# A change to a kernel

A Trainium2 kernel in raw Bass. Each change is traced through the code before it is run; then its result is given, and at the end why.

## The inputs

From the reference program:

~~~python
kernel_name = 'mk_sandwich_d2_jaxref_r8_40e147'
~~~

The reference program's inputs, by name, type and shape:

~~~text
L0_attn_x: float32 [2, 1024, 128]
L0_attn_w: float32 [128]
L0_attn_u: float32 [128]
L0_attn_rk: float32 [128]
L0_attn_rv: float32 [128]
L0_attn_rr: float32 [128]
L0_attn_crk: float32 [128]
L0_attn_crr: float32 [128]
L0_attn_Wk: float32 [128, 128]
L0_attn_Wv: float32 [128, 128]
L0_attn_Wr: float32 [128, 128]
L0_attn_Wck: float32 [512, 128]
L0_attn_Wcv: float32 [128, 512]
L0_attn_Wcr: float32 [128, 128]
L0_attn_ln1_g: float32 [128]
L0_attn_ln1_b: float32 [128]
L0_attn_ln2_g: float32 [128]
L0_attn_ln2_b: float32 [128]
L0_ffn_wf: float32 [128, 128]
L0_ffn_uf: float32 [128, 128]
L0_ffn_bf: float32 [128]
L0_ffn_wi: float32 [128, 128]
L0_ffn_ui: float32 [128, 128]
L0_ffn_bi: float32 [128]
L0_ffn_wc: float32 [128, 128]
L0_ffn_uc: float32 [128, 128]
L0_ffn_bc: float32 [128]
L0_ffn_wo: float32 [128, 128]
L0_ffn_uo: float32 [128, 128]
L0_ffn_bo: float32 [128]
L0_ffn_in_c: float32 [128]
L1_attn_Wq: float32 [128, 128]
L1_attn_bq: float32 [128]
L1_attn_Wk: float32 [128, 128]
L1_attn_bk: float32 [128]
L1_attn_Wv: float32 [128, 128]
L1_attn_bv: float32 [128]
L1_attn_Wo: float32 [128, 128]
L1_attn_bo: float32 [128]
L1_ffn_w_router: float32 [8, 128]
L1_ffn_w_gate: float32 [8, 352, 128]
L1_ffn_w_up: float32 [8, 352, 128]
L1_ffn_w_down: float32 [8, 128, 352]
~~~

## The kernel

This version passes the check below. Parts that the changes do not touch are left out, as marked.

~~~python
from contextlib import ExitStack
import concourse.bass as bass
from concourse import mybir
ALU = mybir.AluOpType
ACT = mybir.ActivationFunctionType
AXX = mybir.AxisListType.X
F32 = mybir.dt.float32
BF16 = mybir.dt.bfloat16
I32 = mybir.dt.int32
U32 = mybir.dt.uint32
B, T, C = 2, 1024, 128
P = 128
NT = B * T // P
TB = T // P
CH = 512
NCH = B * T // CH
QPB = T // CH
TPC = CH // P
H, D = 16, 8
HG = 4
NG = H // HG
E, FI = 8, 352
# ... lines 23 to 26 left out
SCALE = float(D) ** -0.5
# ... lines 28 to 31 left out
        "bq", "bqr", "bk", "bkr"]
ROWS = ["bo", "bv", "bao"]
Q_PART = (0, 0, 0, 1, 1, 2)
# ... lines 35 to 43 stand in the diff
NX = 8
LAG = 6
MROW = 96
def sandwich_kernel(nc, x_in, wt_in, vec_in, rows_in, cos_in, sin_in, wg_in, wu_in, wd_in, wrt_in, out):
    ctx = ExitStack()
    with ctx:
        def sb(name, shape, dt=F32):
            return ctx.enter_context(nc.sbuf_tensor(name, shape, dt))
        sems = {}
        def S(name):
            if name not in sems:
                sems[name] = ctx.enter_context(nc.semaphore(name))
            return sems[name]
        X = sb("X", [P, NT, C])
        XN = sb("XN", [P, NT, C])
        TM = sb("TM", [P, NT, C])
        CT = sb("CT", [P, B * T])
        XS = sb("XS", [P, B, T + 1])
# ... lines 62 to 72 left out
        WRT = sb("WRT", [P, E])
# ... lines 74 to 81 left out
        ARENA = sb("ARENA", [P, 96 * 256])
        ps01 = [ctx.enter_context(nc.psum_tensor(f"bank{i}", [P, CH], F32)) for i in range(2)]
        PSP = [ctx.enter_context(nc.psum_tensor(f"banks{2 + 2 * i}", [P, 2 * CH], F32)) for i in range(2)]
        ps67 = [ctx.enter_context(nc.psum_tensor(f"bank{6 + i}", [P, CH], F32)) for i in range(2)]
        PS = [p[:, :] for p in PSP]
        bank = [ps01[0][:, :], ps01[1][:, :], PSP[0][:, 0:CH], PSP[0][:, CH:], PSP[1][:, 0:CH], PSP[1][:, CH:],
                ps67[0][:, :], ps67[1][:, :]]
        def blk(name):
            k = BLOCKS.index(name)
            return WT[:, k * P:(k + 1) * P]
        def vec(name):
            k = VECS.index(name)
            return VEC[:, k:k + 1]
        def row(name):
            k = ROWS.index(name)
            return ROW[:, k * P:(k + 1) * P]
        ident = blk("ident")
        def arena(kib, n, dt=F32):
            v = ARENA[:, kib * 256:kib * 256 + n]
            return v
        Kc = [arena(0 + 4 * b, T) for b in range(B)]
        Vc = [arena(8 + 4 * b, T) for b in range(B)]
        SR = [arena(16 + 4 * b, T) for b in range(B)]
# ... lines 105 to 109 left out
        AA = [arena(68 + 5 * b, T + 1) for b in range(B)]
# ... lines 111 to 115 left out
        FG = [arena(0 + 2 * k, CH) for k in range(4)]
        IGT = [arena(8 + 2 * k, CH) for k in range(4)]
        GG = [arena(16 + 2 * k, CH) for k in range(4)]
# ... lines 119 to 140 stand in the diff
        HB = [arena(4 + 2 * k, FIP) for k in range(2)]
        HT = [arena(8 + 2 * k, FIP) for k in range(2)]
        XG = [ARENA[:, (12 * 256 + k * P):(12 * 256 + (k + 1) * P)] for k in range(NX)]
        YG = [ARENA[:, (17 * 256 + k * P):(17 * 256 + (k + 1) * P)] for k in range(NX)]
        XC = [ARENA[:, (16 * 256 + k * P):(16 * 256 + (k + 1) * P)] for k in range(2)]
        LOH = arena(20, 2 * NT * P).rearrange("p (n q) -> p n q", q=P)
        HOH = arena(46, 2 * NT * NSP).rearrange("p (n t) -> p n t", t=NSP)
        HVAL = arena(36, 2 * NT * 2 * NSP).rearrange("p (n t) -> p n t", t=2 * NSP)
        YK = [arena(52 + 8 * k, B * T // 2 * 2).rearrange("p (i c) -> p i c", c=C) for k in range(2)]
        LG = arena(84, NT * E).rearrange("p (i e) -> p i e", e=E)
# ... lines 151 to 156 left out
        TOT = arena(74, NT * E).rearrange("p (e i) -> p e i", i=NT)
# ... lines 158 to 166 left out
        PAIR, EMPTY, SLOTW = small[6:9]
        EXT = small[9]
        GIX = sb("GIX", [P, NSP], U32)
        SIX = sb("SIX", [P, NSP], U32)
# ... lines 171 to 193 stand in the diff
                self.eng, self.sem, self.n = eng, S(name), 0
            def __call__(self, ins):
                ins.then_inc(self.sem, 1)
                self.n += 1
            def sync(self):
                self.eng.wait_ge(self.sem, self.n)
        @block.sync
        def _(sp):
            xv = x_in.rearrange("b (i p) c -> b p i c", p=P)
            n0 = BLOCKS.index("wf") * P
            sp.dma_start(X[:, 0:TB, :], xv[0]).then_inc(S("x_loaded0"), 16)
            sp.dma_start(VEC[:, :], vec_in).then_inc(S("vec_loaded"), 16)
            sp.dma_start(WT[:, 0:n0], wt_in[:, 0:n0]).then_inc(S("w1_loaded"), 16)
            sp.dma_start(X[:, TB:NT, :], xv[1]).then_inc(S("x_loaded1"), 16)
            sp.dma_start(WT[:, n0:], wt_in[:, n0:]).then_inc(S("w2_loaded"), 16)
            sp.dma_start(ROW[:, :], rows_in).then_inc(S("w2_loaded"), 16)
            sp.dma_start(COS[:, :], cos_in).then_inc(S("rope_loaded"), 16)
            sp.dma_start(SIN[:, :], sin_in).then_inc(S("rope_loaded"), 16)
            sp.dma_start(WG[:, :, :], wg_in).then_inc(S("moe_loaded"), 16)
# ... lines 213 to 253 stand in the diff
                sp.wait_ge(S(f"m_in_ready{b}"), 1)
                sp.dma_start(xd[:, b * TB:(b + 1) * TB, :], TM[:, b * TB:(b + 1) * TB, :]).then_inc(S("m_stored"), 16)
            for k in range(NX):
                sp.wait_ge(S(f"written{k}"), 16 * len(range(k, NS, NX)))
            yd = YD[0:NPAIR, :].rearrange("(k i p) c -> k p i c", k=2, p=P)
            for b in range(B):
                ts = slice(b * TB, (b + 1) * TB)
                for k in range(2):
                    sp.dma_start(YK[k][:, ts, :], yd[k][:, ts, :]).then_inc(S(f"y_loaded{b}"), 16)
            ov = out.rearrange("b (i p) c -> b p i c", p=P)
            for b in range(B):
                sp.wait_ge(S(f"x_done{b}"), 1)
# ... lines 266 to 268 left out
        def _(pool):
            st = Steps(pool, "pool_steps")
            st(pool.memset(XS[:, :, 0:1], 0.0))
            for b in range(B):
                st(pool.memset(MM[b][:, 0:1], NEG))
                st(pool.memset(SS[b][:, 0:1], 1.0))
                last = pool.memset(AA[b][:, 0:1], 0.0)
# ... lines 276 to 289 left out
            pool.tensor_scalar(WMB[:, 4 * P:8 * P], WT[:, 4 * P:8 * P], OMV[:, 4:5], None,
                               ALU.mult).then_inc(S("mix_scaled"), 1)
            pool.wait_ge(S("w1_loaded"), 16)
            pool.tensor_copy(IDB[:, :], ident).then_inc(S("ident_bf16"), 1)
            pool.wait_ge(S("kc_ready"), 4 * NCH)
            st(pool.memset(ARENA[:, 64 * 256:96 * 256], 0.0))
            st.sync()
            pool.memset(KS[MROW:MROW + 3, :, :, :], 1.0).then_inc(S("stacks_cleared"), 1)
            pool.wait_ge(S("stacks_cleared"), 1)
            pool.wait_ge(S("h_filled"), NCH)
# ... lines 300 to 305 stand in the diff
                if s < NS:
                    if s >= NX:
                        pool.wait_ge(S("x_turned"), s - NX + 1)
# ... lines 309 to 316 left out
        def _(dve):
# ... lines 318 to 350 left out
            def tm(i):
# ... lines 352 to 354 left out
            def add_ln(b, src, nxt):
                tiles = range(b * TB, (b + 1) * TB)
                stats(tiles, src)
                rsqrt(RS, var_of(tiles), tiles)
                scaled(tiles, tm, src, RS)
                st.sync()
                ins = dve.tensor_tensor(X[:, tiles[0]:tiles[-1] + 1, :], X[:, tiles[0]:tiles[-1] + 1, :],
                                        TM[:, tiles[0]:tiles[-1] + 1, :], ALU.add)
                if nxt is None:
                    ins.then_inc(S(f"x_done{b}"), 1)
                    return
                st(ins)
                st.sync()
                stats(tiles, xt)
                rsqrt(RS, var_of(tiles), tiles)
                scaled(tiles, tm, xt, RS, nxt)
# ... lines 371 to 459 left out
            for t in range(B):
                for q in range(QPB):
# ... lines 462 to 465 left out
                    if t == 0:
                        st.sync()
                        dve.scalar_tensor_tensor(out=new, in0=FG[k], scalar=vec("in_c"), in1=IGT[k], op0=ALU.mult,
                                                 op1=ALU.add).then_inc(S("cell_ready"), 1)
                    else:
                        st(dve.tensor_tensor(FG[k], FG[k], CST[0][:, q * CH:(q + 1) * CH], ALU.mult))
                        st.sync()
                        dve.tensor_tensor(new, FG[k], IGT[k], ALU.add).then_inc(S("cell_ready"), 1)
            for b in range(B):
                dve.wait_ge(S("h_ready"), QPB * (b + 1))
                add_ln(b, lambda i: HH[:, i, :], f"a_in_ready{b}")
            dve.wait_ge(S("rope_loaded"), 32)
            for c in range(NCH):
                cs = slice(c % QPB * CH, (c % QPB + 1) * CH)
# ... lines 480 to 549 stand in the diff
                st.sync()
                for i in range(b * TB, (b + 1) * TB):
                    st(dve.max_index(TIX[:, i, :], TOP[:, i, :], LG[:, i, :]))
# ... lines 553 to 557 left out
                for k in range(2):
                    st(dve.tensor_tensor(CHO[:, k, ts, :], blk("iota")[:, 0:E].unsqueeze(1).to_broadcast([P, TB, E]),
                                         TIF[:, k, ts].unsqueeze(2).to_broadcast([P, TB, E]), ALU.is_equal))
                st.sync()
# ... lines 562 to 568 stand in the diff
                st(dve.tensor_scalar(W12[:, 0, ts], W12[:, 1, ts], 1.0, None, ALU.add))
            st.sync()
            st(dve.tensor_tensor_scan(CUM.rearrange("p e i -> p (e i)"), blk("ones"), TOT.rearrange("p e i -> p (e i)"),
# ... lines 572 to 583 left out
            st(dve.tensor_tensor_scan(TEC, blk("ones")[:, 0:E], TE, 0.0, ALU.mult, ALU.add))
# ... lines 585 to 590 left out
            st(dve.tensor_tensor(CUM, CUM, OFF.unsqueeze(2).to_broadcast([P, E, NT]), ALU.add))
            st(dve.tensor_tensor(EXC, blk("iota")[:, 0:NSP].unsqueeze(2).to_broadcast([P, NSP, E]),
# ... lines 593 to 599 stand in the diff
                                 BASE.unsqueeze(1).to_broadcast([P, 2, NT, E]), ALU.mult))
            st(dve.tensor_scalar(EXI[:, :], EXT, float(E - 1), None, ALU.min))
# ... lines 602 to 621 left out
            for k in range(4):
# ... lines 623 to 625 left out
                dve.tensor_tensor(LOH[:, ns, :], blk("iota").unsqueeze(1).to_broadcast([P, NT // 2, P]),
                                  LOF[:, ns].unsqueeze(2).to_broadcast([P, NT // 2, P]), ALU.is_equal)\
                   .then_inc(S("onehots_ready"), 1)
# ... lines 629 to 636 stand in the diff
            st(dve.tensor_tensor(EXT, EMPTY, PAIR, ALU.add))
            st(dve.tensor_tensor(EMPTY, EMPTY, blk("slots")[:, 0:NSP], ALU.mult))
# ... lines 639 to 659 left out
            for b in range(B):
                ts = slice(b * TB, (b + 1) * TB)
# ... lines 662 to 666 left out
        def _(act):
# ... lines 668 to 674 left out
            for n in range(12):
                b, kind, q = n // 6, n % 6 // 2, n % 2
                act.wait_ge(S("kvr_filled"), n + 1)
                dst = (Kc, Vc, SR)[kind][b][:, q * CH:(q + 1) * CH]
# ... lines 679 to 712 left out
            for b in range(B):
# ... lines 714 to 718 left out
                for q in range(QPB):
                    for g in range(3):
                        n = 6 * b + 3 * q + g
                        act.wait_ge(S("gates_filled"), n + 1)
                        dst = (FG, IGT, GG)[g][QPB * b + q]
                        bias = GB0[:, g:g + 1] if b == 0 else vec(("bf", "bi", "bc")[g])
                        act.activation(dst, bank[4 + n % 4][:, :], ACT.Tanh if g == 2 else ACT.Sigmoid, bias=bias)\
                           .then_inc(S("gates_done"), 1)
            for c in range(NCH):
# ... lines 728 to 775 stand in the diff
                act.activation(W12[:, 1, ts], W12[:, 1, ts], ACT.Exp).then_inc(S("gap_exp"), 1)
            for s in range(NS + 2):
# ... lines 778 to 788 left out
                if s >= 2:
# ... lines 790 to 793 left out
                    act.activation(YG[t % NX], bank[6 + t % 2][:, 0:P], ACT.Identity,
                                   scale=SLOTW[:, t:t + 1]).then_inc(S("tile_scaled"), 1)
        @block.tensor
        def _(pe):
            def transposes(src, c, dst, sem):
                for j in range(TPC):
                    ins = pe.transpose(dst[:, j * P:(j + 1) * P], src(c * TPC + j), ident)
                ins.then_inc(S(sem), 1)
            def tm(i):
# ... lines 803 to 832 left out
            def kc_in(c):
# ... lines 834 to 850 left out
                for i in range(TPC):
                    o = bank[6 + c % 2][:, i * P:(i + 1) * P]
                    at = q * CH + i * P
# ... lines 854 to 896 left out
            for c in range(NCH):
                q = c % QPB
                pe.wait_ge(S("cell_ready"), QPB + q + 1)
                for i in range(TPC):
                    o = bank[c][:, i * P:(i + 1) * P]
                    at = q * CH + i * P
                    pe.matmul(o, blk("row0"), row("bo"), start=True, stop=False)
# ... lines 904 to 1025 stand in the diff
                if t >= 2:
                    pe.wait_ge(S("silu_done"), t - 1)
                pe.transpose(bank[t % 2][:, FIP:], XG[t % NX], ident).then_inc(S("x_turned"), 1)
# ... lines 1029 to 1061 left out
_N_OUT = (B, T, C)
def _laid_out(f):
# ... lines 1064 to 1066 left out
    turn = (np.arange(C) // D) * D + (np.arange(C) % D + D // 2) % D
# ... lines 1068 to 1080 left out
    part, pair = np.arange(P)[:, None], np.arange(2 * NT)[None]
# ... lines 1082 to 1097 left out
    for j in range(NF):
        part = down[:, :, j * C:(j + 1) * C]
# ... lines 1100 to 1112 left out
def kernel(**inputs):
# ... lines 1114 to 1118 left out
    for name, a in _laid_out(inputs).items():
        a = np.ascontiguousarray(a)
        arrays[f"in_{name}"] = a
        args.append(nc.dram_tensor(f"in_{name}", a.shape, mybir.dt.from_np(a.dtype), kind="ExternalInput").ap())
    args.append(nc.dram_tensor("out_x", _N_OUT, F32, kind="ExternalOutput").ap())
# ... lines 1124 to 1126 left out
~~~

## The check

Each version is built for the chip and then run in the instruction-level simulator with its race detector on. The run must end, and the outputs must be finite and agree with the reference within bounds. A version can fail by a data race, a semaphore race, a deadlock, NaN or inf, wrong values, a read of memory that it has not written, or a refusal by the build. The simulator fills memory that was never written with NaN and refuses most reads of bytes that still belong to an earlier tile. The race detector takes semaphore waits and drains, with what follows from them, as order. Queue order serves between TensorE's matmuls and transposes, except in the row-tile case below; on another engine it does not order a compute instruction's write after an earlier compute instruction's read, whatever the distance. It also counts as data races, when nothing orders them, two engines on one PSUM bank and 32-partition quadrant, reads included; two matmuls from different row tiles of one tiling mode into one bank and quadrant; and two Pool instructions in which different Q7 cores both read or both write the same 16 partitions, the cores being counted from each operand's start partition. A wait on an engine's compute instruction covers its earlier compute instructions. Most reads of SBUF or PSUM bytes last written under another tensor's name are refused, padding included.

## Change 1, to the kernel above

~~~diff
--- before.py
+++ after.py
@@ -35,9 +35,14 @@
 K_PART = (0, 1, 2, 0, 1, 0)
 NP6 = len(Q_PART)
 STK = D * NP6
-NPT = 8
+NPT = 16
 GROUPS = B * NG
+ROUNDS = GROUPS * QPB
 UNITS = TB * HG
+NU = ROUNDS * UNITS
+NSIDE = HG * TPC * QPB
+AHEAD = NSIDE + 10
+NRING = 3
 NPAIR = 2 * B * T
 NS = (NPAIR + E * (P - 1)) // P
 NSP = 40
@@ -119,22 +124,27 @@
         CST = [arena(24 + 4 * k, T) for k in range(2)]
         HH = arena(40, B * T).rearrange("p (i c) -> p i c", c=C)
         VS = ARENA[:, 0:32 * 256].rearrange("p (i h e) -> p i h e", h=H, e=32)
-        PT = [arena(32 + 4 * k, T) for k in range(NPT)]
-        RT1 = [arena(48 + 2 * k, CH) for k in range(2)]
-        RT2 = [arena(52 + 2 * k, CH) for k in range(2)]
-        PARTS = [ARENA[:, (56 + 3 * k) * 256:(59 + 3 * k) * 256].bitcast(BF16).rearrange("p (s t) -> p s t", s=3)
-                 for k in range(2)]
-        QS = ARENA[:, 64 * 256:80 * 256].bitcast(BF16).rearrange("p (s h t) -> p s h t", s=2, h=HG)
+        PT = [arena(32 + 2 * k, CH) for k in range(NPT)]
+        RT1 = [arena(32 + 2 * k, CH) for k in range(4)]
+        RT2 = [arena(40 + 2 * k, CH) for k in range(4)]
+        PARTS = [ARENA[:, (48 + 3 * k) * 256:(51 + 3 * k) * 256].bitcast(BF16).rearrange("p (s t) -> p s t", s=3)
+                 for k in range(4)]
+        QS = ARENA[:, 64 * 256:80 * 256].bitcast(BF16).rearrange("p (s q h t) -> p s q h t", s=2, q=QPB, h=HG)
         KS = ARENA[:, 80 * 256:96 * 256].bitcast(BF16).rearrange("p (s h t) -> p s h t", s=2, h=HG)
         OT = XN
-        OE = XS[:, :, :].rearrange("p b t -> p (b t)")[:, 0:T]
+        XSF = XS[:, :, :].rearrange("p b t -> p (b t)")
+        OE = XSF[:, 0:CH]
+        OC = [XSF[:, CH + k * 256:CH + k * 256 + TPC * HG * (D + 1)].rearrange("p (t j e) -> p t j e", j=HG, e=D + 1)
+              for k in range(2)]
+        PO = XSF[:, 2 * CH:4 * CH].rearrange("p (i c) -> p i c", c=C)
         IDB = sb("IDB", [P, P], BF16)
-        MX = sb("MX", [P, HG * TB, QPB])
-        MQ = sb("MQ", [P, HG * TB])
-        MR = sb("MR", [P, HG * TB])
-        M3 = sb("M3", [P, 3, HG * TB], BF16)
-        M3T = sb("M3T", [3 * HG * TB, P], BF16)
-        RDEN = sb("RDEN", [P, QPB, TPC, HG])
+        NM = HG * TPC
+        MX = sb("MX", [P, 2, NM, QPB])
+        MQ = sb("MQ", [P, NM])
+        MR = sb("MR", [P, NM])
+        M3 = sb("M3", [P, 3, NM], BF16)
+        M3T = sb("M3T", [3 * NM, P], BF16)
+        RDEN = sb("RDEN", [P, 2, TPC, HG])
         QD = nc.dram_tensor("q_stacks", (P, NP6, B * T), BF16, kind="Internal").ap()
         KD = nc.dram_tensor("k_stacks", (P, NP6, B * T), BF16, kind="Internal").ap()
         SL = [arena(0 + 2 * k, FI) for k in range(2)]
@@ -171,23 +181,26 @@
         EXI = sb("EXI", [P, NSP], I32)
         XD = nc.dram_tensor("moe_in", (B * T, C), F32, kind="Internal").ap()
         YD = nc.dram_tensor("moe_out", (NPAIR + NSP * P, C), F32, kind="Internal").ap()
-        def side_work(g):
-            at = [[] for _ in range(UNITS)]
-            if g + 1 < GROUPS:
-                todo = [("scores", g + 1, j, qt, kk) for j in range(HG) for qt in range(TB) for kk in range(QPB)]
-                last = 26
-                for k, op in enumerate(todo):
-                    at[k * last // len(todo)].append(op)
-                at[29].append(("maxima", g + 1))
-            if g >= 1:
-                at[9].append(("output", g - 1, 0))
-                at[10].append(("output", g - 1, 1))
-            return at
-        FIRST_SIDE = [("scores", 0, j, qt, kk) for j in range(HG) for qt in range(TB) for kk in range(QPB)]
-        FIRST_SIDE += [("maxima", 0)]
-        LAST_SIDE = [("output", GROUPS - 1, 0), ("output", GROUPS - 1, 1)]
-        every = FIRST_SIDE + [op for g in range(GROUPS) for ops in side_work(g) for op in ops] + LAST_SIDE
+        at_unit = {}
+        for n in range(ROUNDS * NSIDE):
+            rnd, k = n // NSIDE, n % NSIDE
+            at_unit.setdefault(n - AHEAD, []).append(("scores", rnd, k // (TPC * QPB), k // QPB % TPC, k % QPB))
+        for rnd in range(ROUNDS):
+            at_unit.setdefault((rnd + 1) * NSIDE + 2 - AHEAD, []).append(("maxima", rnd))
+            at_unit.setdefault(min((rnd + 1) * UNITS + 9, NU), []).append(("output", rnd))
+        free = NU - AHEAD + NSIDE + 6
+        for c in range(NCH):
+            at_unit.setdefault(free + c if c < QPB else NU, []).append(("turn", c))
+        for c in range(NCH):
+            at_unit.setdefault(free + 5 + c if c < QPB else NU, []).append(("project", c))
+        every = [op for u in sorted(at_unit) for op in at_unit[u]]
         side_at = {op: k for k, op in enumerate(every)}
+        BEFORE = [op for u in sorted(at_unit) if u < 0 for op in at_unit[u]]
+        def side_bank(op):
+            return bank[side_at[op] % NRING]
+        def side_used(op):
+            n = side_at[op]
+            return S(f"side{n % NRING}_used"), n // NRING + 1
         block = ctx.enter_context(nc.Block())
         class Steps:
             def __init__(self, eng, name):
@@ -213,41 +226,47 @@
             sp.dma_start(WU[:, :, :], wu_in).then_inc(S("moe_loaded"), 16)
             sp.dma_start(WD[:, :, :, :], wd_in).then_inc(S("moe_loaded"), 16)
             sp.dma_start(WRT[:, :], wrt_in).then_inc(S("moe_loaded"), 16)
+            def load_stacks(g):
+                b, h0, slot = g // NG, g % NG * HG, g % 2
+                if g == 0:
+                    sp.wait_ge(S("stacks_cleared"), 1)
+                for k in range(4):
+                    sp.wait_ge(S(f"parts_stored{k}"), 48 * (b + 1))
+                v = KD.rearrange("(h d) s t -> h (d s) t", d=D)[h0:h0 + HG, :, b * T:(b + 1) * T]
+                sp.dma_start(KS[0:STK, slot, :, :], v.rearrange("h r t -> r h t")).then_inc(S(f"stacks_loaded{slot}"), 16)
+                for half in range(QPB):
+                    c = QPB * b + half
+                    v = QD.rearrange("(h d) s t -> h (d s) t", d=D)[h0:h0 + HG, :, c * CH:(c + 1) * CH]
+                    sp.dma_start(QS[0:STK, slot, half, :, :], v.rearrange("h r t -> r h t"))\
+                      .then_inc(S(f"stacks_loaded{slot}"), 16)
+            def place_maxima(rnd):
+                sp.wait_ge(*side_used(("maxima", rnd)))
+                for k in range(3):
+                    dst = QS[MROW + k:MROW + k + 1, rnd // QPB % 2, rnd % QPB, :, :].rearrange("p h (t q) -> p (h t) q", q=P)
+                    sp.dma_start(dst, M3T[k * NM:(k + 1) * NM, :]).then_inc(S("maxima_placed"), 16)
             for n in range(2 * NCH):
                 c, side = n // 2, n % 2
                 sp.wait_ge(S("parts_ready"), n + 1)
                 ts = slice(c * CH, (c + 1) * CH)
-                src, dst = PARTS[n % 2], (QD, KD)[side]
+                src, dst = PARTS[n % 4], (QD, KD)[side]
                 at = 0
                 for k in (3, 2, 1):
                     if side == 0:
                         s1 = src[:, 3 - k:4 - k, :].to_broadcast([P, k, CH])
                     else:
                         s1 = src[:, 0:k, :]
-                    sp.dma_start(dst[:, at:at + k, ts], s1).then_inc(S(f"parts_stored{n % 2}"), 16)
+                    sp.dma_start(dst[:, at:at + k, ts], s1).then_inc(S(f"parts_stored{n % 4}"), 16)
                     at += k
-            def load_stacks(g):
-                b, h0, slot = g // NG, g % NG * HG, g % 2
-                ts = slice(b * T, (b + 1) * T)
-                for dst, src in ((QS, QD), (KS, KD)):
-                    v = src.rearrange("(h d) s t -> h (d s) t", d=D)[h0:h0 + HG, :, ts].rearrange("h r t -> r h t")
-                    sp.dma_start(dst[0:STK, slot, :, :], v).then_inc(S(f"stacks_loaded{slot}"), 16)
-            def place_maxima(g):
-                sp.wait_ge(S("side_used"), side_at[("maxima", g)] + 1)
-                for k in range(3):
-                    dst = QS[MROW + k:MROW + k + 1, g % 2, :, :].rearrange("p h (t q) -> p (h t) q", q=P)
-                    sp.dma_start(dst, M3T[k * HG * TB:(k + 1) * HG * TB, :]).then_inc(S("maxima_placed"), 16)
-            sp.wait_ge(S("stacks_cleared"), 1)
-            for k in range(2):
-                sp.wait_ge(S(f"parts_stored{k}"), 48 * NCH)
-            load_stacks(0)
+                if n == 3:
+                    load_stacks(0)
             load_stacks(1)
             place_maxima(0)
             for g in range(GROUPS):
+                place_maxima(2 * g + 1)
                 if g + 1 < GROUPS:
-                    place_maxima(g + 1)
+                    place_maxima(2 * g + 2)
                 if g + 2 < GROUPS:
-                    sp.wait_ge(S("scores_filled"), UNITS * (g + 1))
+                    sp.wait_ge(S("scores_filled"), QPB * UNITS * (g + 1))
                     load_stacks(g + 2)
             xd = XD.rearrange("(i p) c -> p i c", p=P)
             for b in range(B):
@@ -300,6 +319,37 @@
             st(pool.memset(ARENA[:, 0:32 * 256], 0.0))
             st.sync()
             pool.memset(VS[:, :, :, D:D + 1], 1.0).then_inc(S("v_cleared"), 1)
+            for n in range(2 * NCH):
+                t1, t2, parts = RT1[n % 4], RT2[n % 4], PARTS[n % 4]
+                pool.wait_ge(S("part0_ready"), n + 1)
+                pool.tensor_tensor(t2, t1, parts[:, 0, :], ALU.subtract).then_inc(S("rest_ready"), 1)
+                pool.wait_ge(S("part1_ready"), n + 1)
+                pool.tensor_tensor(parts[:, 2, :], t2, parts[:, 1, :], ALU.subtract).then_inc(S("parts_ready"), 1)
+            def split_maxima(rnd):
+                pool.wait_ge(S("maxima_found"), rnd + 1)
+                st(pool.tensor_scalar(MQ[:, :], MQ[:, :], -1.0, None, ALU.mult))
+                if rnd >= 1:
+                    pool.wait_ge(S("side_filled"), side_at[("maxima", rnd - 1)] + 1)
+                st.sync()
+                st(pool.tensor_copy(M3[:, 0, :], MQ[:, :]))
+                st.sync()
+                st(pool.tensor_tensor(MR[:, :], MQ[:, :], M3[:, 0, :], ALU.subtract))
+                st.sync()
+                st(pool.tensor_copy(M3[:, 1, :], MR[:, :]))
+                st.sync()
+                pool.tensor_tensor(M3[:, 2, :], MR[:, :], M3[:, 1, :], ALU.subtract).then_inc(S("maxima_ready"), 1)
+            def place_output(rnd):
+                pool.wait_ge(S("denominators_ready"), rnd + 1)
+                b, h0, i0 = rnd // QPB // NG, rnd // QPB % NG * HG, (rnd // QPB // NG * QPB + rnd % QPB) * TPC
+                dst = OT[:, i0:i0 + TPC, h0 * D:(h0 + HG) * D].rearrange("p t (j d) -> p t j d", d=D)
+                pool.tensor_tensor(dst, OC[rnd % 2][:, :, :, 0:D],
+                                   RDEN[:, rnd % 2, :, :].unsqueeze(3).to_broadcast([P, TPC, HG, D]), ALU.mult)\
+                    .then_inc(S("output_placed"), 1)
+            split_maxima(0)
+            for rnd in range(1, ROUNDS):
+                split_maxima(rnd)
+                place_output(rnd - 1)
+            place_output(ROUNDS - 1)
             pool.wait_ge(S("m_stored"), 32)
             pool.wait_ge(S("slots_ready"), 1)
             for s in range(NS + LAG):
@@ -480,70 +530,56 @@
                 for side in range(2):
                     n = 2 * c + side
                     names = (("bq", "bqr"), ("bk", "bkr"))[side]
-                    t1, t2, parts = RT1[n % 2], RT2[n % 2], PARTS[n % 2]
+                    t1, t2 = RT1[n % 4], RT2[n % 4]
+                    if n >= 4:
+                        dve.wait_ge(S("parts_ready"), n - 3)
                     for k, (dst, tab) in enumerate(((t1, COS), (t2, SIN))):
                         m = 2 * n + k
                         dve.wait_ge(S("qk_filled"), m + 1)
-                        dve.scalar_tensor_tensor(out=dst, in0=bank[m % 8][:, :], scalar=vec(names[k]),
+                        dve.scalar_tensor_tensor(out=dst, in0=bank[m % 7][:, :], scalar=vec(names[k]),
                                                  in1=tab[:, cs], op0=ALU.add, op1=ALU.mult)\
                            .then_inc(S("qk_used"), 1)
                     dve.wait_ge(S("qk_used"), 2 * n + 2)
                     dve.tensor_tensor(t1, t1, t2, ALU.add).then_inc(S("roped"), 1)
-                    dve.wait_ge(S("part0_ready"), n + 1)
-                    dve.tensor_tensor(t2, t1, parts[:, 0, :], ALU.subtract).then_inc(S("rest_ready"), 1)
-                    dve.wait_ge(S("part1_ready"), n + 1)
-                    dve.tensor_tensor(parts[:, 2, :], t2, parts[:, 1, :], ALU.subtract)\
-                       .then_inc(S("parts_ready"), 1)
-            def side(op):
-                n = side_at[op]
-                dve.wait_ge(S("side_filled"), n + 1)
-                o = bank[n % 2]
-                if op[0] == "scores":
-                    _, g, j, qt, kk = op
-                    dve.tensor_reduce(MX[:, j * TB + qt, kk:kk + 1], o[:, :], AXX, ALU.max)\
-                       .then_inc(S("side_used"), 1)
-                    if (j, qt, kk) == (HG - 1, TB - 1, QPB - 1):
-                        dve.wait_ge(S("side_used"), n + 1)
-                        st(dve.tensor_tensor(MQ[:, :], MX[:, :, 0], MX[:, :, 1], ALU.max))
-                        st.sync()
-                        st(dve.tensor_scalar(M3[:, 0, :], MQ[:, :], -1.0, None, ALU.mult))
-                        st.sync()
-                        st(dve.scalar_tensor_tensor(out=MR[:, :], in0=MQ[:, :], scalar=-1.0, in1=M3[:, 0, :],
-                                                    op0=ALU.mult, op1=ALU.subtract))
-                        st.sync()
-                        st(dve.tensor_copy(M3[:, 1, :], MR[:, :]))
-                        st.sync()
-                        dve.tensor_tensor(M3[:, 2, :], MR[:, :], M3[:, 1, :], ALU.subtract)\
-                           .then_inc(S("maxima_ready"), 1)
-                elif op[0] == "maxima":
-                    if op[1] >= 1:
-                        dve.wait_ge(S("maxima_placed"), 48 * op[1])
-                    dve.tensor_copy(M3T[:, :], o[:, :].bitcast(BF16)[0:3 * HG * TB, 0:P]).then_inc(S("side_used"), 1)
-                else:
-                    _, g, half = op
-                    b, h0 = g // NG, g % NG * HG
-                    v = o[:, :].rearrange("p (t j e) -> p t j e", j=HG, e=32)
-                    st(dve.reciprocal(RDEN[:, half, :, :], v[:, :, :, D]))
-                    st.sync()
-                    i0 = b * TB + half * TPC
-                    dst = OT[:, i0:i0 + TPC, h0 * D:(h0 + HG) * D].rearrange("p t (j d) -> p t j d", d=D)
-                    dve.tensor_tensor(dst, v[:, :, :, 0:D], RDEN[:, half, :, :].unsqueeze(3).to_broadcast([P, TPC, HG, D]),
-                                      ALU.mult).then_inc(S("side_used"), 1)
-            for op in FIRST_SIDE:
-                side(op)
-            for g in range(GROUPS):
-                for ops in side_work(g):
-                    for op in ops:
-                        side(op)
-            for op in LAST_SIDE:
-                side(op)
-            for b in range(B):
-                dve.wait_ge(S("proj_filled"), QPB * (b + 1))
-                add_ln(b, lambda i: bank[4 + i // TPC][:, i % TPC * P:(i % TPC + 1) * P], f"m_in_ready{b}")
+            def denominators(rnd):
+                dve.wait_ge(*side_used(("output", rnd)))
+                if rnd >= 2:
+                    dve.wait_ge(S("output_placed"), rnd - 1)
+                dve.reciprocal(RDEN[:, rnd % 2, :, :], OC[rnd % 2][:, :, :, D]).then_inc(S("denominators_ready"), 1)
+            def whole_maxima(rnd):
+                for k in range(NRING):
+                    dve.wait_ge(*side_used(("scores", rnd, HG - 1, TPC - 1 - (k + 1) // 2, (k + 1) % 2)))
+                if rnd >= 1:
+                    dve.wait_ge(S("maxima_ready"), rnd)
+                dve.tensor_tensor(MQ[:, :], MX[:, rnd % 2, :, 0], MX[:, rnd % 2, :, 1], ALU.max)\
+                   .then_inc(S("maxima_found"), 1)
+            def projected(b):
+                for c in range(QPB * b, QPB * (b + 1)):
+                    dve.wait_ge(*side_used(("project", c)))
+                add_ln(b, lambda i: PO[:, i % TB, :], f"m_in_ready{b}")
+            for u in range(-AHEAD, NU + 1):
+                for op in at_unit.get(u, ()):
+                    if op[0] == "scores":
+                        _, rnd, j, qt, kk = op
+                        dve.wait_ge(S("side_filled"), side_at[op] + 1)
+                        if rnd >= 2 and (j, qt, kk) == (0, 0, 0):
+                            dve.wait_ge(S("maxima_ready"), rnd - 1)
+                        dve.tensor_reduce(MX[:, rnd % 2, j * TPC + qt, kk:kk + 1], side_bank(op)[:, :], AXX, ALU.max)\
+                           .then_inc(side_used(op)[0], 1)
+                        if rnd >= 1 and (j, qt, kk) == (0, 0, 1):
+                            whole_maxima(rnd - 1)
+                        elif (rnd, j, qt, kk) == (ROUNDS - 1, HG - 1, TPC - 1, QPB - 1):
+                            whole_maxima(rnd)
+                    elif op == ("output", ROUNDS - 1):
+                        denominators(ROUNDS - 1)
+                    elif op[0] == "project" and op[1] % QPB == QPB - 1:
+                        projected(op[1] // QPB)
+                if u % UNITS == 14 and u >= UNITS:
+                    denominators(u // UNITS - 1)
             for b in range(B):
                 ts = slice(b * TB, (b + 1) * TB)
                 dve.wait_ge(S("router_filled"), b + 1)
-                st(dve.tensor_copy(LG[:, ts, :], bank[b][:, 0:TB * E].rearrange("p (i e) -> p i e", e=E)))
+                st(dve.tensor_copy(LG[:, ts, :], bank[(7, 3)[b]][:, 0:TB * E].rearrange("p (i e) -> p i e", e=E)))
                 st.sync()
                 for i in range(b * TB, (b + 1) * TB):
                     st(dve.max(TOP[:, i, :], LG[:, i, :]))
@@ -562,7 +598,7 @@
                 dve.tensor_tensor(CHS[:, ts, :], CHO[:, 0, ts, :], CHO[:, 1, ts, :], ALU.add)\
                    .then_inc(S("choices_ready"), 1)
             dve.wait_ge(S("counts_filled"), 1)
-            st(dve.tensor_copy(TOT, bank[3][:, 0:NT * E].rearrange("p (i e) -> p e i", e=E)))
+            st(dve.tensor_copy(TOT, bank[1][:, 0:NT * E].rearrange("p (i e) -> p e i", e=E)))
             for b in range(B):
                 ts = slice(b * TB, (b + 1) * TB)
                 dve.wait_ge(S("gap_exp"), b + 1)
@@ -593,7 +629,7 @@
                                  TEC.unsqueeze(1).to_broadcast([P, NSP, E]), ALU.is_ge))
             st.sync()
             st(dve.tensor_tensor(BASE, CUM.rearrange("p e i -> p i e"),
-                                 bank[2][:, 0:NT * E].rearrange("p (i e) -> p i e", e=E), ALU.add))
+                                 bank[0][:, 0:NT * E].rearrange("p (i e) -> p i e", e=E), ALU.add))
             st(dve.tensor_reduce(EXT, EXC, AXX, ALU.add))
             st.sync()
             st(dve.tensor_tensor(PPOS.rearrange("p (k i) e -> p k i e", k=2), CHO,
@@ -629,8 +665,8 @@
             for k in range(2):
                 st(dve.memset(HB[k][:, FI:FIP], 0.0))
             dve.wait_ge(S("table_filled"), 1)
-            st(dve.tensor_copy(PAIR, bank[4][:, 0:NSP]))
-            st(dve.tensor_copy(SLOTW, bank[4][:, NSP:2 * NSP]))
+            st(dve.tensor_copy(PAIR, bank[2][:, 0:NSP]))
+            st(dve.tensor_copy(SLOTW, bank[2][:, NSP:2 * NSP]))
             st.sync()
             st(dve.tensor_scalar(EMPTY, PAIR, 0.0, None, ALU.is_equal))
             st.sync()
@@ -728,48 +764,79 @@
                 act.wait_ge(S("h_filled"), c + 1)
                 act.activation(HH[:, c * TPC:(c + 1) * TPC, :].rearrange("p i c -> p (i c)"), bank[c][:, :],
                                ACT.Tanh).then_inc(S("h_ready"), 1)
+            def part(k, n):
+                parts = PARTS[n % 4]
+                if k == 0:
+                    act.wait_ge(S("roped"), n + 1)
+                    if n >= 4:
+                        act.wait_ge(S(f"parts_stored{n % 4}"), 48 * (n // 4))
+                    act.activation(parts[:, 0, :], RT1[n % 4], ACT.Identity).then_inc(S("part0_ready"), 1)
+                else:
+                    act.wait_ge(S("rest_ready"), n + 1)
+                    act.activation(parts[:, 1, :], RT2[n % 4], ACT.Identity).then_inc(S("part1_ready"), 1)
             for c in range(NCH):
                 act.wait_ge(S("a_transposed"), c + 1)
-                act.activation(CT[:, c * CH:(c + 1) * CH], bank[4 + c][:, :], ACT.Identity)\
-                   .then_inc(S("a_evacuated"), 1)
-                if c % QPB == QPB - 1:
-                    for n in range(2 * (c - 1), 2 * (c + 1)):
-                        t1, t2, parts = RT1[n % 2], RT2[n % 2], PARTS[n % 2]
-                        act.wait_ge(S("roped"), n + 1)
-                        if n >= 2:
-                            act.wait_ge(S(f"parts_stored{n % 2}"), 48 * (n // 2))
-                        act.activation(parts[:, 0, :], t1, ACT.Identity).then_inc(S("part0_ready"), 1)
-                        act.wait_ge(S("rest_ready"), n + 1)
-                        act.activation(parts[:, 1, :], t2, ACT.Identity).then_inc(S("part1_ready"), 1)
+                act.activation(CT[:, c * CH:(c + 1) * CH], bank[7][:, :], ACT.Identity).then_inc(S("a_evacuated"), 1)
+            for n in range(2 * NCH + 1):
+                if n < 2 * NCH:
+                    part(0, n)
+                if n >= 1:
+                    part(1, n - 1)
             act.wait_ge(S("v_cleared"), 1)
             for c in range(NCH):
                 act.wait_ge(S("v_filled"), c + 1)
                 act.activation(VS[:, c * TPC:(c + 1) * TPC, :, 0:D],
-                               bank[c][:, :].rearrange("p (t h d) -> p t h d", h=H, d=D), ACT.Identity)\
+                               bank[(4 * NCH + c) % 7][:, :].rearrange("p (t h d) -> p t h d", h=H, d=D), ACT.Identity)\
                    .then_inc(S("v_ready"), 1)
-            for k in range(2):
-                act.wait_ge(S(f"parts_stored{k}"), 48 * NCH)
-            for u in range(GROUPS * UNITS + 1):
-                g = u // UNITS
-                if u < GROUPS * UNITS:
-                    act.wait_ge(S("scores_filled"), u + 1)
-                    if u >= NPT:
-                        act.wait_ge(S("av_steps"), (u - NPT) // HG + 1)
-                    for q in range(1):
-                        act.activation(PT[u % NPT], PS[u % 2], ACT.Exp, scale=SCALE).then_inc(S("exp_done"), 1)
-                if (u % UNITS == 4 and g >= 1) or u == GROUPS * UNITS:
-                    act.wait_ge(S("av_steps"), TB * g)
-                    if g >= 2:
-                        act.wait_ge(S("side_filled"), side_at[("output", g - 2, 1)] + 1)
-                    for q in range(QPB):
-                        act.activation(OE[:, q * CH:(q + 1) * CH], bank[6 + q][:, :], ACT.Identity)\
-                           .then_inc(S("o_evacuated"), 1)
-            for c in range(NCH):
-                act.wait_ge(S("o_transposed"), c + 1)
-                act.activation(CT[:, c * CH:(c + 1) * CH], bank[c][:, :], ACT.Identity).then_inc(S("ot_evacuated"), 1)
+            def take_side(op):
+                if op[0] == "scores":
+                    return
+                act.wait_ge(S("side_filled"), side_at[op] + 1)
+                o = side_bank(op)
+                if op[0] == "maxima":
+                    if op[1] >= 1:
+                        act.wait_ge(S("maxima_placed"), 48 * op[1])
+                    ins = act.activation(M3T[:, :], o[:, :].bitcast(BF16)[0:3 * NM, 0:P], ACT.Identity)
+                elif op[0] == "output":
+                    if op[1] >= 2:
+                        act.wait_ge(S("output_placed"), op[1] - 1)
+                    v = o[:, :].rearrange("p (t j e) -> p t j e", j=HG, e=32)
+                    ins = act.activation(OC[op[1] % 2], v[:, :, :, 0:D + 1], ACT.Identity)
+                elif op[0] == "turn":
+                    c = op[1]
+                    ins = act.activation(CT[:, c * CH:(c + 1) * CH], o[:, :], ACT.Identity)
+                else:
+                    c = op[1]
+                    if c == QPB:
+                        act.wait_ge(S("m_in_ready0"), 1)
+                    ins = act.activation(PO[:, c % QPB * TPC:(c % QPB + 1) * TPC, :].rearrange("p i c -> p (i c)"),
+                                         o[:, :], ACT.Identity)
+                ins.then_inc(side_used(op)[0], 1)
+            def evacuate(rnd):
+                act.wait_ge(S("av_steps"), TB * (rnd + 1))
+                if rnd >= 1:
+                    act.wait_ge(S("side_filled"), side_at[("output", rnd - 1)] + 1)
+                act.activation(OE, bank[6 + rnd % 2][:, :], ACT.Identity).then_inc(S("o_evacuated"), 1)
+            for op in BEFORE:
+                take_side(op)
+            for k in range(4):
+                act.wait_ge(S(f"parts_stored{k}"), 96)
+            for u in range(NU):
+                act.wait_ge(S("scores_filled"), u + 1)
+                if u >= NPT:
+                    act.wait_ge(S("av_steps"), (u - NPT) // HG + 1)
+                act.activation(PT[u % NPT], bank[3 + u % NRING][:, :], ACT.Exp, scale=SCALE)\
+                   .then_inc(S("exp_done"), 1)
+                for op in at_unit.get(u, ()):
+                    take_side(op)
+                if u % UNITS == 4 and u >= UNITS:
+                    evacuate(u // UNITS - 1)
+            evacuate(ROUNDS - 1)
+            for op in at_unit[NU]:
+                take_side(op)
             for c in range(NCH):
                 act.wait_ge(S("m_transposed"), c + 1)
-                act.activation(CT[:, c * CH:(c + 1) * CH], bank[c][:, :], ACT.Identity).then_inc(S("m_evacuated"), 1)
+                act.activation(CT[:, c * CH:(c + 1) * CH], bank[3 + c][:, :], ACT.Identity).then_inc(S("m_evacuated"), 1)
             for b in range(B):
                 act.wait_ge(S("logit_gap"), b + 1)
                 ts = slice(b * TB, (b + 1) * TB)
@@ -904,122 +971,122 @@
                     pe.matmul(o, CT[:, c * CH + i * P:c * CH + (i + 1) * P], blk("wo"), start=False, stop=False)
                     ins = pe.matmul(o, CST[1][:, at:at + P], blk("uo"), start=False, stop=True)
                 ins.then_inc(S("h_filled"), 1)
+            def turn_a(c):
+                if c >= 1:
+                    pe.wait_ge(S("a_evacuated"), c)
+                transposes(tm, c, bank[7], "a_transposed")
             def qk_in(c):
                 pe.wait_ge(S("a_evacuated"), c + 1)
                 for k, name in enumerate(("aq", "aqr", "ak", "akr")):
                     m = 4 * c + k
-                    if m >= 8:
-                        pe.wait_ge(S("qk_used"), m - 7)
-                    pe.matmul(bank[m % 8][:, :], blk(name), CT[:, c * CH:(c + 1) * CH], start=True, stop=True)\
+                    if m >= 7:
+                        pe.wait_ge(S("qk_used"), m - 6)
+                    pe.matmul(bank[m % 7][:, :], blk(name), CT[:, c * CH:(c + 1) * CH], start=True, stop=True)\
                       .then_inc(S("qk_filled"), 1)
             for b in range(B):
                 pe.wait_ge(S(f"a_in_ready{b}"), 1)
-                if b == 1:
-                    pe.wait_ge(S("qk_used"), 8)
+                if b == 0:
+                    pe.wait_ge(S("h_ready"), NCH)
                 for q in range(QPB):
-                    transposes(tm, QPB * b + q, bank[4 + QPB * b + q], "a_transposed")
+                    turn_a(QPB * b + q)
                 for q in range(QPB):
-                    if QPB * b + q == 1:
-                        pe.wait_ge(S("a_evacuated"), 2)
                     qk_in(QPB * b + q)
             for c in range(NCH):
-                pe.wait_ge(S("qk_used"), 8 + c + 1)
+                m = 4 * NCH + c
+                pe.wait_ge(S("qk_used"), m - 6)
                 for i in range(TPC):
-                    o = bank[c][:, i * P:(i + 1) * P]
+                    o = bank[m % 7][:, i * P:(i + 1) * P]
                     pe.matmul(o, blk("row0"), row("bv"), start=True, stop=False)
                     ins = pe.matmul(o, CT[:, c * CH + i * P:c * CH + (i + 1) * P], blk("av"), start=False, stop=True)
                 ins.then_inc(S("v_filled"), 1)
             pe.wait_ge(S("qk_used"), 4 * NCH)
-            pe.wait_ge(S("v_ready"), NCH)
             pe.wait_ge(S("ident_bf16"), 1)
             def side(op):
                 n = side_at[op]
-                if n >= 2:
-                    pe.wait_ge(S("side_used"), n - 1)
-                o = bank[n % 2]
+                if n >= NRING:
+                    pe.wait_ge(*side_used(every[n - NRING]))
+                else:
+                    pe.wait_ge(S("v_ready"), NCH)
+                o = side_bank(op)
                 if op[0] == "scores":
-                    _, g, j, qt, kk = op
-                    if (j, qt, kk) == (0, 0, 0):
-                        pe.wait_ge(S(f"stacks_loaded{g % 2}"), 32 * (g // 2 + 1))
-                    ins = pe.matmul(o[:, :], QS[0:MROW, g % 2, j, qt * P:(qt + 1) * P],
+                    _, rnd, j, qt, kk = op
+                    g, half = rnd // QPB, rnd % QPB
+                    if (half, j, qt, kk) == (0, 0, 0, 0):
+                        pe.wait_ge(S(f"stacks_loaded{g % 2}"), 48 * (g // 2 + 1))
+                    ins = pe.matmul(o[:, :], QS[0:MROW, g % 2, half, j, qt * P:(qt + 1) * P],
                                     KS[0:MROW, g % 2, j, kk * CH:(kk + 1) * CH], start=True, stop=True)
                 elif op[0] == "maxima":
                     pe.wait_ge(S("maxima_ready"), op[1] + 1)
-                    ins = pe.transpose(o[:, :].bitcast(BF16)[0:3 * HG * TB, 0:P],
+                    ins = pe.transpose(o[:, :].bitcast(BF16)[0:3 * NM, 0:P],
                                        M3[:, :, :].rearrange("p s m -> p (s m)"), IDB[:, :])
+                elif op[0] == "output":
+                    pe.wait_ge(S("o_evacuated"), op[1] + 1)
+                    for t in range(TPC):
+                        ins = pe.transpose(o[:, t * P:(t + 1) * P], OE[:, t * P:(t + 1) * P], ident)
+                elif op[0] == "turn":
+                    c = op[1]
+                    pe.wait_ge(S("output_placed"), NG * QPB * (c // QPB + 1))
+                    for t in range(TPC):
+                        ins = pe.transpose(o[:, t * P:(t + 1) * P], OT[:, c * TPC + t, :], ident)
                 else:
-                    _, g, half = op
-                    pe.wait_ge(S("o_evacuated"), QPB * g + half + 1)
-                    for t in range(TPC):
-                        at = half * CH + t * P
-                        ins = pe.transpose(o[:, t * P:(t + 1) * P], OE[:, at:at + P], ident)
+                    c = op[1]
+                    pe.wait_ge(*side_used(("turn", c)))
+                    for i in range(TPC):
+                        oi = o[:, i * P:(i + 1) * P]
+                        pe.matmul(oi, blk("row0"), row("bao"), start=True, stop=False)
+                        ins = pe.matmul(oi, CT[:, c * CH + i * P:c * CH + (i + 1) * P], blk("ao"), start=False,
+                                        stop=True)
                 ins.then_inc(S("side_filled"), 1)
             def scores(u):
-                g, kt, j = u // UNITS, u % UNITS // HG, u % HG
+                rnd, kt, j = u // UNITS, u % UNITS // HG, u % HG
+                g = rnd // QPB
                 if u % UNITS == 0:
-                    pe.wait_ge(S("maxima_placed"), 48 * (g + 1))
-                if u >= 2:
-                    pe.wait_ge(S("exp_done"), u - 1)
-                for q in range(QPB):
-                    ins = pe.matmul(PS[u % 2][:, q * CH:(q + 1) * CH], KS[:, g % 2, j, kt * P:(kt + 1) * P],
-                                    QS[:, g % 2, j, q * CH:(q + 1) * CH], start=True, stop=True)
-                ins.then_inc(S("scores_filled"), 1)
+                    pe.wait_ge(S("maxima_placed"), 48 * (rnd + 1))
+                if u >= NRING:
+                    pe.wait_ge(S("exp_done"), u - NRING + 1)
+                pe.matmul(bank[3 + u % NRING][:, :], KS[:, g % 2, j, kt * P:(kt + 1) * P],
+                          QS[:, g % 2, rnd % QPB, j, :], start=True, stop=True).then_inc(S("scores_filled"), 1)
             def weigh(k):
-                g, kt = k // TB, k % TB
+                rnd, kt = k // TB, k % TB
+                g = rnd // QPB
                 pe.wait_ge(S("exp_done"), HG * (k + 1))
-                if kt == 0 and g >= 1:
-                    pe.wait_ge(S("o_evacuated"), QPB * g)
-                for q in range(QPB):
-                    for j in range(HG):
-                        ins = pe.matmul(bank[6 + q][32 * j:32 * (j + 1), :],
-                                        VS[:, g // NG * TB + kt, g % NG * HG + j, :],
-                                        PT[(HG * k + j) % NPT][:, q * CH:(q + 1) * CH],
-                                        start=kt == 0, stop=kt == TB - 1)
+                if kt == 0 and rnd >= 2:
+                    pe.wait_ge(S("o_evacuated"), rnd - 1)
+                for j in range(HG):
+                    ins = pe.matmul(bank[6 + rnd % 2][32 * j:32 * (j + 1), :],
+                                    VS[:, g // NG * TB + kt, g % NG * HG + j, :], PT[(HG * k + j) % NPT],
+                                    start=kt == 0, stop=kt == TB - 1)
                 ins.then_inc(S("av_steps"), 1)
-            for op in FIRST_SIDE:
+            for op in BEFORE:
                 side(op)
-            for g in range(GROUPS):
-                work = side_work(g)
-                for v in range(UNITS):
-                    u = g * UNITS + v
-                    scores(u)
-                    for op in work[v]:
-                        side(op)
-                    if u % HG == HG - 1 and u >= HG:
-                        weigh(u // HG - 1)
-            weigh(GROUPS * TB - 1)
-            for op in LAST_SIDE:
+            for u in range(NU):
+                scores(u)
+                for op in at_unit.get(u, ()):
+                    side(op)
+                if u % HG == 2 and u >= HG:
+                    weigh(u // HG - 1)
+            weigh(NU // HG - 1)
+            for op in at_unit[NU]:
                 side(op)
-            pe.wait_ge(S("side_used"), len(every))
-            pe.wait_ge(S("exp_done"), GROUPS * UNITS)
-            for c in range(NCH):
-                transposes(lambda i: OT[:, i, :], c, bank[c], "o_transposed")
-            for c in range(NCH):
-                pe.wait_ge(S("ot_evacuated"), c + 1)
-                for i in range(TPC):
-                    o = bank[4 + c][:, i * P:(i + 1) * P]
-                    pe.matmul(o, blk("row0"), row("bao"), start=True, stop=False)
-                    ins = pe.matmul(o, CT[:, c * CH + i * P:c * CH + (i + 1) * P], blk("ao"), start=False, stop=True)
-                ins.then_inc(S("proj_filled"), 1)
             pe.wait_ge(S("moe_loaded"), 64)
             for b in range(B):
                 pe.wait_ge(S(f"m_in_ready{b}"), 1)
                 for q in range(QPB):
-                    transposes(tm, QPB * b + q, bank[QPB * b + q], "m_transposed")
+                    transposes(tm, QPB * b + q, bank[3 + QPB * b + q], "m_transposed")
             for b in range(B):
                 pe.wait_ge(S("m_evacuated"), NCH)
                 for i in range(b * TB, (b + 1) * TB):
-                    ins = pe.matmul(bank[b][:, (i % TB) * E:(i % TB + 1) * E], CT[:, i * P:(i + 1) * P], WRT[:, :],
+                    ins = pe.matmul(bank[(7, 3)[b]][:, (i % TB) * E:(i % TB + 1) * E], CT[:, i * P:(i + 1) * P], WRT[:, :],
                                     start=True, stop=True)
                 ins.then_inc(S("router_filled"), 1)
             pe.wait_ge(S("choices_ready"), B)
             chosen = CHS.rearrange("p i e -> p (i e)")
-            pe.matmul(bank[2][:, 0:NT * E], blk("tri"), chosen, start=True, stop=True)
-            pe.matmul(bank[3][:, 0:NT * E], blk("ones"), chosen, start=True, stop=True).then_inc(S("counts_filled"), 1)
+            pe.matmul(bank[0][:, 0:NT * E], blk("tri"), chosen, start=True, stop=True)
+            pe.matmul(bank[1][:, 0:NT * E], blk("ones"), chosen, start=True, stop=True).then_inc(S("counts_filled"), 1)
             for n in range(2 * NT):
                 if n % (NT // 2) == 0:
                     pe.wait_ge(S("onehots_ready"), n // (NT // 2) + 1)
-                ins = pe.matmul(bank[4][:, 0:2 * NSP], LOH[:, n, :], HVAL[:, n, :], start=n == 0, stop=n == 2 * NT - 1)
+                ins = pe.matmul(bank[2][:, 0:2 * NSP], LOH[:, n, :], HVAL[:, n, :], start=n == 0, stop=n == 2 * NT - 1)
             ins.then_inc(S("table_filled"), 1)
             def turn_x(t):
                 pe.wait_ge(S(f"gathered{t % NX}"), 16 * (t // NX + 1))
~~~

### Trace

1. Hunks in order.
 - Constants: NPT 16, and new ROUNDS, NU, NSIDE, AHEAD, NRING.
 - Arena: PT, RT1, RT2, PARTS, QS re-cut. OE, OC and PO carved from XS. MQ, MR, M3 and M3T resized; MX and RDEN declared anew at the same size.
 - Schedule: `at_unit`, `every`, `BEFORE`, `side_bank` and `side_used` replace `side_work`, on banks 0-2 and `side{0..2}_used`.
 - SP: four parts slots, three DMAs per stack load, `place_maxima` per round.
 - Pool: residuals of the split, `split_maxima`, `place_output`.
 - DVE: rope, side maxima, denominators, `projected`.
 - DVE: router and count banks renumbered.
 - ACT: `part`, `take_side`, `evacuate`, exp on banks 3-5.
 - PE: `turn_a` on bank 7, qk on seven banks, side ops, scores, weigh, router banks.

2. Constants by hand: TB=8, TPC=4, QPB=2, GROUPS=8, ROUNDS=16, UNITS=32, NU=512, NSIDE=32, AHEAD=42, NRING=3.

3. Memory. PT takes KiB 32-64, RT1 32-40, RT2 40-48, PARTS 48-60, QS 64-80, KS 80-96. QS holds 2·2·4·512 = 8192 bf16 = 16 KiB, which fits. XS has 2050 floats: OE 0-512, OC at 512 and 768 with 144 each, PO 1024-2048. All fit.

4. Does RT2 destroy HH (KiB 40-48) too early? RT2[0..1] covers tiles 0-7, and DVE writes it only after `qk_filled`, which follows `a_in_ready0`. RT2[2..3] covers tiles 8-15, read in `add_ln(1, ...)`, whose `st.sync()` after `scaled` completes those reads before DVE reaches rope. Closed. The earlier users of KiB 32-40 are in left-out lines.

5. PSUM at the qk stage. `pe.wait_ge(S("h_ready"), NCH)` clears banks 0-3 and the earlier ACT gate reads of 4-7. For m=7, `qk_used` 1 frees bank 0. V goes to (16+c)%7 = 2,3,4,5; `m - 6` = 10 means m=9, bank 2, is used. Side ops 0-2 also wait `v_ready` 4 after `qk_used` 16. Closed.

6. Rope slots. At n=4 DVE waits `parts_ready` 1, which follows ACT's reads of RT1[0] and RT2[0] through `part1_ready`. ACT waits `parts_stored0` 48 before rewriting PARTS[0]. PT waits for 96 on all four slots. Closed.

7. Semaphore race on `side{k}_used`, which both DVE and ACT increment? PE fills op n only after `pe.wait_ge(*side_used(every[n - NRING]))`, so each bank's next increment follows the previous one. The order is total. Closed.

8. `whole_maxima` waits on ring entries (qt,kk) = (3,1), (2,0), (2,1), not (3,0). Is (3,0) unprotected? The wait for (3,1) is on a later DVE instruction and covers its earlier ones. MQ reuse waits `maxima_ready` rnd; M3 reuse waits `side_filled` of the previous maxima. Closed.

9. First maxima: scores 0-33 sit at u=-42..-9; DVE starts `whole_maxima(0)` after n=33, score (1,0,0,1). The maxima op is at 32+2-42 = -8, after it. No cycle. Middle trip g=3: `place_maxima(8)` depends on unit 9·32-40 = 248, before `scores_filled` 256, which load 5 needs. Group 5 scores start at 320-42 = 278. No cycle.

10. PE weighs k at u%4==2, so av_steps 8 comes at u=34 and ACT's `evacuate(0)` at u=36; output 0 is at 41, denominators at 46. `weigh` of round 2 waits `o_evacuated` 1, the evacuation of bank 6. OC and RDEN reuse wait `output_placed`. Closed.

11. Last trip of the schedule. Scores end at 511-42 = 469, the last maxima at 512+2-42 = 472, output 15 at min(521,512) = 512. `free = NU - AHEAD + NSIDE + 6` = 512-42+32+6 = 508. Turns 0,1 go to 508 and 509; turns 2,3 to 512. Projects use `free + 5 + c if c < QPB else NU`: project 0 at 513, project 1 at 514, projects 2 and 3 at 512.

12. Does anything visit 513 or 514? PE runs `for u in range(NU)` and then `for op in at_unit[NU]`, so it stops at 512. ACT has the same two loops. DVE runs `for u in range(-AHEAD, NU + 1)`, also ending at 512. `every` is built from all of `sorted(at_unit)`, so both projects get numbers, at the very end, and no build-time lookup fails. No engine issues them.

13. Consequence on DVE: `projected(op[1] // QPB)` runs when op[1]%2 == 1. Project 1 is never visited, so `projected(0)` never runs and its `add_ln` to `m_in_ready0` never happens. Project 3, at 512, calls `projected(1)`, which first waits for projects 2 and 3.

14. Consequence on ACT, at u=512: output 15, turns 2 and 3 are taken, then project 2. With c == QPB it executes `act.wait_ge(S("m_in_ready0"), 1)`. The only printed producer of that name is `projected(0)`, so the value stays 0. ACT stops.

15. The others: DVE waits in `projected(1)` for project 2's `side_used`, which ACT would give. SP waits `m_in_ready0` before its `xd` store. PE, after its side ops, waits `m_in_ready0` before `m_transposed`. Pool waits `m_stored` 32. Nobody can move.

16. Could PE or ACT halt earlier for another reason? Turn 0 at 508 waits `output_placed` 8; output 7 is at 265 and its denominators at 270, long met. Output 15 needs `evacuate(15)`, which ACT runs before `at_unit[NU]`, after `weigh(127)`. Fine. Indices up to 512 are consecutive, so the ring waits are satisfiable.

17. Weighing: the printed buffers and banks show no race before the tail. The riskiest, RT2 over HH, is closed by step 4. The missing projects do not depend on timing: units 513 and 514 lie beyond every loop, and ACT, DVE, PE, SP and Pool end waiting for `m_in_ready0` or what follows from it. The forecast is a hang at the end of attention on every schedule.

Verdict before the run: it deadlocks (chance of passing: 3 in 100).

### Result

The version deadlocked.

~~~text
DeadlockException: Deadlock detected!
simulate(): machine quiescent with 52 timeline(s) still parked — deadlock:
  core 0 I-224: parked on SemWait { wait: SyncWait { sync_type: semaphore, id: 120, ant_name: Some("m_in_ready0"), wait_mode: sem_ge_imm, wait_value: Some(1), wait_reg: None }, receive_overhead_ns: 0 }
  core 0 I-2889: parked on SemWait { wait: SyncWait { sync_type: semaphore, id: 115, ant_name: Some("side2_used"), wait_mode: sem_ge_imm, wait_value: Some(183), wait_reg: None }, receive_overhead_ns: 11 }
  core 0 I-522: parked on SemWait { wait: SyncWait { sync_type: semaphore, id: 121, ant_name: Some("m_stored"), wait_mode: sem_ge_imm, wait_value: Some(32), wait_reg: None }, receive_overhead_ns: 8 }
  core 0 I-5381: parked on SemWait { wait: SyncWait { sync_type: semaphore, id: 120, ant_name: Some("m_in_ready0"), wait_mode: sem_ge_imm, wait_value: Some(1), wait_reg: None }, receive_overhead_ns: 8 }
[cut]
~~~

## Trying a fix

Steps 11 to 15 found it. Side2_used 183 is op 548, project 2, held at m_in_ready0, which only the unissued projects 0 and 1 release; m_stored 32 follows. The list is cut. NSIDE in `free` pushed them past NU; scores end at 469, so drop it.

~~~diff
--- before.py
+++ after.py
@@ -189,5 +189,5 @@
             at_unit.setdefault((rnd + 1) * NSIDE + 2 - AHEAD, []).append(("maxima", rnd))
             at_unit.setdefault(min((rnd + 1) * UNITS + 9, NU), []).append(("output", rnd))
-        free = NU - AHEAD + NSIDE + 6
+        free = NU - AHEAD + 6
         for c in range(NCH):
             at_unit.setdefault(free + c if c < QPB else NU, []).append(("turn", c))
~~~

With `free` 476, turns 0 and 1 fall at 476 and 477, projects at 481 and 482, after the last maxima at 472 and before output 14 at 489. Turn 0 needs `output_placed` 8, long met, so `projected(0)` runs before project 2. Ring numbers follow `every`. New risk: `add_ln(0)` now overlaps attention, and left-out scratch of `stats` could clash with live arena or `OT`. The printed buffers are disjoint, which weighs for passing. Chance of passing: 88 in 100.

The patched version passed the check.

The run confirms that with `free` at 476 every project is issued and the kernel ends with values within bounds; the patched version was not run on a chip. It is a cure: the missing producer now runs, no wait was added, and nothing of the change is given up. The clash that the forecast feared in left-out `stats` scratch did not show. The printed schedule has no other key past `NU`.

## Why change 1 failed

The rule comes from the code: a wait for a count needs an increment that some engine issues, and a number in `every` issues nothing.

Before the change, projections stood in program order after the unit loop, under `proj_filled`. Side work was keyed into a list of `UNITS` entries, where an index past the end would have failed at the build. The dictionary `at_unit` takes any key.

A chip would hang too (not run); the Trainium skill's page "Debugging Trainium Hangs" lists unsatisfiable semaphore waits as a cause.

The trace in hindsight. Steps 11 and 12 decided it, and they hold: the first two projects lie past every loop. Steps 13 to 15 followed the missing increment to all five engines; the four waits printed from the cut list, which names no engines, agree with that.

The pass of the patched version, which differs only in `free`, bears out for the simulator what steps 3 to 10 closed on memory, banks and side semaphores. Step 4 left the earlier users of KiB 32-40 to left-out lines; no run showed a fault there.

To carry over. When work is placed at computed unit numbers, compute the largest key and compare it with the last unit that each engine's loop visits, since an op past the end gets a number but is never issued.
